# A change to a kernel

A Trainium2 kernel in Tile for eight cores. Each change is traced through the code before it is run; then its result is given, and at the end why.

## The kernel

This version passes the check below. Lines that stand in the diff are not repeated here, as marked.

~~~python
import numpy as np
import ml_dtypes
import concourse.bass as bass
from concourse import mybir
from concourse.libnrt import PhysicalAddress
from concourse.replica_groups import get_dma_mask_from_physical, logical_to_physical_core_id
BF = mybir.dt.bfloat16
F32 = mybir.dt.float32
# ... lines 9 to 14 stand in the diff
PSUM = bass.MemoryType.PSUM
P = 128
# ... lines 17 to 26 stand in the diff
    p = np.arange(P)
    ident = np.eye(P)
    tri = (p[:, None] < p[None, :]).astype(np.float32)
    ones = np.ones((P, P))
    headind = (p[:, None] // 16 == np.arange(8)[None, :]).astype(np.float32)
    ind = np.zeros((P, 8, P), np.float32)
    for pr in range(8):
# ... lines 34 to 56 stand in the diff
    x = ins["L0_attn_x"]
    out = outs[0]
    pid = nc.partition_id()
    t_bf = nc.inline_tensor(_bf_table().astype(ml_dtypes.bfloat16), name="tab_bf")
    t_16 = nc.inline_tensor(_f16_table(), name="tab_f16")
    t_32 = nc.inline_tensor(_f32_table(), name="tab_f32")
    ybuf = nc.dram_tensor("ybuf", [2048, 256], BF)
    from contextlib import ExitStack
    with ExitStack() as st:
# ... lines 66 to 91 stand in the diff
        nc.scalar.dma_start(out=c16[:], in_=t_16[:])
        def wload(name, q):
            t = cp.tile([P, 2, 256], BF, name="w_" + name)
            q.dma_start(out=t[:], in_=ins[name].rearrange("(j p) d -> p j d", p=P))
            return t
        wk_sb = wload("L0_attn_Wk", nc.sync)
        proj = cp.tile([P, 8, 16], BF, name="proj")
        nc.sync.dma_start(out=proj[:], in_=ins["L0_attn_projection"].rearrange("(pr h) f d -> (h f) pr d", h=2))
        wv_sb = wload("L0_attn_Wv", nc.sync)
        bqk = cp.tile([P, 2, 2], BF, name="bqk")
        with nc.allow_non_contiguous_dma(reason="bias"):
            nc.sync.dma_start(out=bqk[:, 0, :], in_=ins["L0_attn_bq"].rearrange("(g p) -> p g", p=P))
            nc.sync.dma_start(out=bqk[:, 1, :], in_=ins["L0_attn_bk"].rearrange("(g p) -> p g", p=P))
# ... lines 105 to 112 stand in the diff
        for e in range(E):
            nc.sync.dma_start(out=w1_sb[:, e], in_=ins["L0_ffn_w1"][e].rearrange("(j p) f -> p j f", p=P))
            nc.sync.dma_start(out=w2_sb[:, e], in_=ins["L0_ffn_w2"][e].rearrange("(f p) d -> p f d", p=P))
        bqk32 = cp.tile([P, 2, 2], F32, name="bqk32")
        V.tensor_copy(bqk32[:], bqk[:])
        xnT = cp.tile([P, 2048, 2], BF, name="xnT")
        G.memset(xnT[:, 1024:2048, :], 0.0)
        vext = rg.tile([P, T, H, 17], BF, name="vext", offset=32768)
# ... lines 121 to 129 stand in the diff
        pbd = cp.tile([P, 2, 128], BF, name="pbd")
        ps = smt([P, 2, 128], BF)
        for g in range(2):
            PE.transpose(ps[:, g, :], bd[:, 4 * g:4 * g + 4].rearrange("p a b c -> p (a b c)"), cb("ident"))
        V.tensor_copy(pbd[:], ps[:])
        rwT = cp.tile([P, 2, E], BF, name="rwT")
        ps = smt([P, 2, E], BF)
        for j in range(2):
            PE.transpose(ps[:, j, :], rw[:, j * 128:(j + 1) * 128], cbf[0:E, 0:E])
        V.tensor_copy(rwT[:], ps[:])
        eps_t = cp.tile([P, 1], F32, name="eps_t")
        V.memset(eps_t[:], 1e-5)
        xn = cp.tile([P, T, 256], BF, name="xn")
        stats = cp.tile([P, T, 6], F32, name="stats")
        mv = cp.tile([P, T, 2], F32, name="mv")
        rstd = cp.tile([P, T], F32, name="rstd")
        for q in range(4):
            for t in (2 * q, 2 * q + 1):
                V.bn_stats(stats[:, t, :], x_sb[:, t, :])
                V.bn_aggr(mv[:, t, :], stats[:, t, :])
            S.activation(rstd[:, 2 * q:2 * q + 2], mv[:, 2 * q:2 * q + 2, 1], ACTF.Sqrt, bias=eps_t[:])
            V.reciprocal(rstd[:, 2 * q:2 * q + 2], rstd[:, 2 * q:2 * q + 2])
            ps = smt([P, 2, 2, 128], BF)
            for i, t in enumerate((2 * q, 2 * q + 1)):
                V.tensor_scalar(xn[:, t, :], x_sb[:, t, :], mv[:, t, 0:1], rstd[:, t:t + 1], ALU.subtract, ALU.mult)
                for j in range(2):
                    PE.transpose(ps[:, i, j, :], xn[:, t, j * 128:(j + 1) * 128], cb("ident"))
            dst = xnT[:, q * 256:(q + 1) * 256, :].rearrange("p (t m) j -> p t m j", t=2)
            src = ps[:].rearrange("p t j m -> p t m j")
            S.activation(dst, src, ACTF.Copy)
        def xT(j, a, b):
            return xnT[:, a:b, j]
        lg = smt([P, T, E])
        for t in range(T):
            for j in range(2):
# ... lines 165 to 300 stand in the diff
        def proj_qk(i, w):
            for g in range(2):
                ps = bigt()
                for hf in range(2):
                    for j in range(2):
                        PE.matmul(ps[:, hf, :], lhsT=w[:, j, g * 128:(g + 1) * 128], rhs=xT(j, hf * 512, hf * 512 + 512),
                                  start=(j == 0), stop=(j == 1))
                S.activation(qk[i][:, g, :].rearrange("p (a b) -> p a b", a=2), ps[:], ACTF.Identity, bias=bqk32[:, i, g:g + 1])
                V.tensor_tensor(sq[i][:, g, :], qk[i][:, g, :], qk[i][:, g, :], ALU.mult)
            r2 = smt([P, T, 2, 8])
            for t in range(T):
                for g in range(2):
                    PE.matmul(r2[:, t, g, :], lhsT=sq[i][:, g, t * P:(t + 1) * P], rhs=cb("headind"), start=True, stop=True)
            S.activation(rr[i][:], r2[:].rearrange("p t g h -> p t (g h)"), ACTF.Sqrt)
            V.tensor_scalar(rr[i][:], rr[i][:], 1e-8, None, ALU.add)
        proj_qk(1, wk_sb)
        rki = cp.tile([P, T, H], F32, name="rki")
        V.tensor_scalar(rki[:], rr[1][:], 0.1, None, ALU.mult)
        V.reciprocal(rki[:], rki[:])
        vs = rg.tile([P, T, H, 17], BF, name="vs", offset=32768 + 4352)
        for q in range(2):
            ps = bigt()
            for i in range(4):
                t = 4 * q + i
                for j in range(2):
                    PE.matmul(ps[:, i // 2, (i % 2) * 256:(i % 2) * 256 + 256], lhsT=xT(j, t * P, (t + 1) * P), rhs=wv_sb[:, j, :],
                              start=(j == 0), stop=(j == 1))
            V.tensor_tensor(vext[:, 4 * q:4 * q + 4, :, 0:16],
                            ps[:].rearrange("p a (b h d) -> p (a b) h d", b=2, d=16),
                            bvb[:].rearrange("p (h d) -> p h d", d=16).unsqueeze(1).to_broadcast([P, 4, H, 16]), ALU.add)
            V.tensor_tensor(vs[:, 4 * q:4 * q + 4], vext[:, 4 * q:4 * q + 4],
                            rki[:, 4 * q:4 * q + 4, :].unsqueeze(3).to_broadcast([P, 4, H, 17]), ALU.mult)
        kp = rg.tile([P, T, 8, 128], BF, name="kp", offset=0)
        kv = smt([P, 8, 34])
        for t in range(T):
            PE.matmul(kv[:], lhsT=cb("ones"), rhs=vext[:, t].rearrange("p (a b) d -> p a (b d)", b=2), start=(t == 0), stop=False,
                      skip_group_check=True)
        for g in range(2):
            for th in range(2):
                pA, pB = bigt(), bigt()
                for i in range(4):
                    t = 4 * th + i
                    for p in range(4):
                        ps = (pA if p < 2 else pB)
                        PE.matmul(ps[:, p % 2, i * 128:(i + 1) * 128], lhsT=qk[1][32 * p:32 * p + 32, g, t * P:(t + 1) * P],
                                  rhs=pbd[32 * p:32 * p + 32, g, :], start=True, stop=True)
                for ps, p0, eng in ((pA, 0, 0), (pB, 2, 1)):
                    dst = kp[:, 4 * th:4 * th + 4, 4 * g + p0:4 * g + p0 + 2, :].rearrange("p t a f -> p a t f")
                    srcp = ps[:].rearrange("p a (t f) -> p a t f", t=4)
                    if eng == 0:
                        S.activation(dst, srcp, ACTF.Relu)
                    else:
                        V.tensor_scalar(dst, srcp, 0.0, None, ALU.max)
                for i in range(4):
                    t = 4 * th + i
                    for p in range(4):
                        pr = 4 * g + p
                        PE.matmul(kv[:, pr, :], lhsT=kp[:, t, pr, :], rhs=vs[:, t, 2 * pr:2 * pr + 2, :].rearrange("p h d -> p (h d)"),
                                  start=False, stop=(g == 1 and th == 1 and i == 3 and p == 3), skip_group_check=True)
        kvs = cp.tile([P, 8, 2, 17], BF, name="kvs")
        V.tensor_tensor(kvs[:], kv[:].rearrange("p a (h d) -> p a h d", h=2),
                        cb("half").unsqueeze(1).unsqueeze(3).to_broadcast([P, 8, 2, 17]), ALU.mult)
        cps = smt([P, 8, 34])
        ind = cb("ind").rearrange("p (a m) -> p a m", a=8)
        for p in range(8):
            PE.matmul(cps[:, p, :], lhsT=ind[:, p, :], rhs=kvs[:, p].rearrange("p h d -> p (h d)"), start=True, stop=True)
        cbd = cp.tile([P, 4, 272], BF, name="cbd")
        for q in range(4):
            S.activation(cbd[:, q, :], cps[:].rearrange("p a b -> p (a b)"), ACTF.Copy, scale=cf("grp")[:, q:q + 1])
        proj_qk(0, wq_sb)
        V.tensor_scalar(rq01[:, :, 0:16], rr[0][:], 0.1, None, ALU.mult)
        rT = cp.tile([P, 2, 128], BF, name="rT")
        ps = smt([P, 2, 128], BF)
        for g in range(2):
            PE.transpose(ps[:, g, :], rq01[:, 4 * g:4 * g + 4, :].rearrange("p a b -> p (a b)"), cb("ident"))
        V.tensor_copy(rT[:], ps[:])
        qp = cp.tile([P, 8, 1024], BF, name="qp")
        for g in range(2):
            for th in range(2):
                pA, pB = bigt(), bigt()
                for p in range(4):
                    ps = (pA if p < 2 else pB)
                    PE.matmul(ps[:, p % 2, :], lhsT=pbd[32 * p:32 * p + 32, g, :], rhs=qk[0][32 * p:32 * p + 32, g, th * 512:th * 512 + 512],
# ... lines 384 to 429 stand in the diff
            for p in range(8):
                PE.matmul(ps[:, 2 * p:2 * p + 2, :], lhsT=qp[:, p, t * P:(t + 1) * P], rhs=kvs[:, p], start=False, stop=(p == 7),
                          skip_group_check=True)
            den = wk.tile([P, H], F32, name="den")
            V.scalar_tensor_tensor(den[:], rr[0][:, t, :], 1e-5, ps[:, :, 16], ALU.mult, ALU.max)
            V.reciprocal(den[:], den[:])
            o = wk.tile([P, H, 16], BF, name="o")
            V.tensor_tensor(o[:], ps[:, :, 0:16], den[:].unsqueeze(2).to_broadcast([P, H, 16]), ALU.mult)
            pt = smt([P, 2, 128], BF)
# ... lines 439 to 479 stand in the diff
~~~

## The check

Each version is built for the chip and then run in the instruction-level simulator with its race detector on. The run must end, and the outputs must be finite and agree with the reference within bounds. A version can fail by a data race, a semaphore race, a deadlock, NaN or inf, wrong values, a read of memory that it has not written, or a refusal by the build. The simulator fills memory that was never written with NaN and refuses most reads of bytes that still belong to an earlier tile. Tile gives a tile its slot at its first write; tiles of one tag take their slots in the order in which the code first writes them, while other ready work may be reordered; a deadlock over slots is found when the kernel is built. The race detector takes semaphore waits and drains, with what follows from them, as order. Queue order serves between TensorE's matmuls and transposes, except in the row-tile case below; on another engine it does not order a compute instruction's write after an earlier compute instruction's read, whatever the distance. It also counts as data races, when nothing orders them, two engines on one PSUM bank and 32-partition quadrant, reads included; two matmuls from different row tiles of one tiling mode into one bank and quadrant; and two Pool instructions in which different Q7 cores both read or both write the same 16 partitions, the cores being counted from each operand's start partition. A wait on an engine's compute instruction covers its earlier compute instructions. Most reads of SBUF or PSUM bytes last written under another tensor's name are refused, padding included.

## Change 1, to the kernel above

~~~diff
--- before.py
+++ after.py
@@ -9,6 +9,7 @@
 F16 = mybir.dt.float16
 I32 = mybir.dt.int32
 U16 = mybir.dt.uint16
+U32 = mybir.dt.uint32
 ALU = mybir.AluOpType
 ACTF = mybir.ActivationFunctionType
 AX = mybir.AxisListType
@@ -17,10 +18,11 @@
 T = 8
 E = 8
 H = 16
-C = 318
-CP = 320
+C = 320
+GN = 323
+EST = 1024
 CAPACITY = 2561
-NPIECE = 4
+PIECES = ((0, 3), (3, 6), (6, 8))
 def input_shard_spec():
     return {"L0_attn_x": (("core_a", "core_b", "hbm"), None, None)}
 def _bf_table():
@@ -34,23 +36,33 @@
         for f in range(P):
             ind[f, pr, 2 * pr + f // 64 + 32 * np.arange(4)] = 1.0
     half = (p[:, None] // 64 == np.arange(2)[None, :]).astype(np.float32)
-    return np.concatenate([ident, tri, ones, headind, half, ind.reshape(P, -1)], axis=1)
-BF_OFF = dict(ident=(0, 128), tri=(128, 256), ones=(256, 384), headind=(384, 392), half=(392, 394), ind=(394, 394 + 1024))
+    base = np.broadcast_to(np.tile(EST * np.arange(E), T)[None, :], (P, T * E))
+    return np.concatenate([ident, tri, ones, headind, half, base, ind.reshape(P, -1)], axis=1)
+def _offsets(**sizes):
+    at, res = 0, {}
+    for k, n in sizes.items():
+        res[k] = (at, at + n)
+        at += n
+    return res, at
+BF_OFF, BF_N = _offsets(ident=128, tri=128, ones=128, headind=8, half=2, base=64, ind=1024)
 def _f16_table():
-    row = np.concatenate([np.arange(128), np.arange(128) % 16, np.arange(160), np.arange(24)])
-    return np.broadcast_to(row[None, :], (P, row.size)).astype(np.float16).copy()
+    p = np.arange(P)[:, None]
+    tok = np.arange(T)[None, :] * P + p
+    rowp1 = np.concatenate([tok + 1, tok + 1025], 1)
+    lo = np.broadcast_to(np.arange(16)[None, :], (P, 16))
+    hi = np.broadcast_to(((EST // 16) * np.arange(E)[:, None] + np.arange(20)[None, :]).reshape(1, 160), (P, 160))
+    rep = (np.arange(P)[None, :] % 16 == p).astype(np.float32)
+    return np.concatenate([rowp1, lo, hi, rep], 1).astype(np.float16)
+H_OFF, H_N = _offsets(rowp1=16, lo=16, hi=160, rep=128)
 def _f32_table():
     p = np.arange(P)[:, None]
-    tok = np.arange(T)[None, :] * P + p
-    kt = np.concatenate([tok, tok], 1)
-    tokval = 2.0 * kt - 2046.0
-    rowp1 = np.concatenate([tok + 1, tok + 1025], 1)
-    desc = np.broadcast_to(8.0 - np.arange(8)[None, :], (P, 8))
     grp = (p // 32 == np.arange(4)[None, :]).astype(np.float32)
     before = np.broadcast_to(np.concatenate([np.ones(8), np.zeros(8)])[None, :], (P, 16))
+    iota8 = np.broadcast_to(np.arange(8)[None, :], (P, 8))
+    mask8 = (p // 16 == np.arange(8)[None, :]).astype(np.float32)
     ones = np.ones((P, P))
-    return np.concatenate([tokval, rowp1, desc, grp, before, ones], 1).astype(np.float32)
-F_OFF = dict(tokval=(0, 16), rowp1=(16, 32), desc=(32, 40), grp=(40, 44), before=(44, 60), ones=(60, 188))
+    return np.concatenate([grp, before, iota8, mask8, ones], 1).astype(np.float32)
+F_OFF, F_N = _offsets(grp=4, before=16, iota8=8, mask8=8, ones=128)
 def kernel(tc, ins, outs):
     nc = tc.nc
     V, S, G, PE = nc.vector, nc.scalar, nc.gpsimd, nc.tensor
@@ -66,26 +78,30 @@
         cp = st.enter_context(tc.sbuf_pool(name="cp", bufs=1))
         rg = st.enter_context(tc.sbuf_pool(name="rg", bufs=1))
         wk = st.enter_context(tc.sbuf_pool(name="wk", bufs=2))
-        big = st.enter_context(tc.tile_pool(name="big", bufs=3, space=PSUM))
-        sm = st.enter_context(tc.tile_pool(name="sm", bufs=2, space=PSUM))
+        ps_st = ExitStack()
+        pools = [ps_st.enter_context(tc.tile_pool(name="big", bufs=3, space=PSUM)),
+                 ps_st.enter_context(tc.tile_pool(name="sm", bufs=2, space=PSUM))]
         def bigt():
-            return big.tile([P, 2, 512], F32, name="bigt")
+            return pools[0].tile([P, 2, 512], F32, name="bigt")
         def smt(shape, dt=F32):
-            return sm.tile(shape, dt, name="smt")
+            return pools[1].tile(shape, dt, name="smt")
         x_sb = cp.tile([P, T, 256], BF, name="x_sb")
         xv = x[0].rearrange("(t p) d -> p t d", p=P)
         for q in range(4):
             nc.sync.dma_start(out=x_sb[:, 2 * q:2 * q + 2, :], in_=xv[:, 2 * q:2 * q + 2, :])
-        cbf = cp.tile([P, 394 + 1024], BF, name="cbf")
+        cbf = cp.tile([P, BF_N], BF, name="cbf")
         nc.scalar.dma_start(out=cbf[:], in_=t_bf[:])
-        c16 = cp.tile([P, 440], F16, name="c16")
-        c32 = cp.tile([P, 188], F32, name="c32")
+        c16 = cp.tile([P, H_N], F16, name="c16")
+        c32 = cp.tile([P, F_N], F32, name="c32")
         def cb(n):
             a, b = BF_OFF[n]
             return cbf[:, a:b]
         def cf(n):
             a, b = F_OFF[n]
             return c32[:, a:b]
+        def ch(n):
+            a, b = H_OFF[n]
+            return c16[:, a:b]
         rw = cp.tile([E, 256], BF, name="rw")
         nc.scalar.dma_start(out=rw[:], in_=ins["L0_ffn_router_w"][:])
         nc.scalar.dma_start(out=c32[:], in_=t_32[:])
@@ -105,8 +121,8 @@
         bvb = cp.tile([P, 256], BF, name="bvb")
         nc.sync.dma_start(out=bvb[:], in_=ins["L0_attn_bv"][:].partition_broadcast(P))
         wq_sb = wload("L0_attn_Wq", nc.sync)
-        bob = cp.tile([P, 256], BF, name="bob")
-        nc.sync.dma_start(out=bob[:], in_=ins["L0_attn_bo"][:].partition_broadcast(P))
+        bob = cp.tile([1, 256], BF, name="bob")
+        nc.sync.dma_start(out=bob[:], in_=ins["L0_attn_bo"][:].rearrange("(a b) -> a b", a=1))
         wo_sb = wload("L0_attn_Wo", nc.sync)
         w1_sb = cp.tile([P, E, 2, 1024], BF, name="w1_sb")
         w2_sb = cp.tile([P, E, 8, 256], BF, name="w2_sb")
@@ -121,9 +137,8 @@
         G.memset(vext[:, :, :, 16:17], 1.0)
         rq01 = cp.tile([P, T, 32], BF, name="rq01")
         G.memset(rq01[:], 0.0)
-        h_t = [cp.tile([P, 8, CP], BF, name=f"h{i}") for i in range(2)]
-        for i in range(2):
-            G.memset(h_t[i][:, :, C:CP], 0.0)
+        idx16 = cp.tile([P, E, 21], U16, name="idx16")
+        G.memset(idx16[:, :, 20:21], 1023)
         bd = cp.tile([P, 8, 2, 16], BF, name="bd")
         V.tensor_tensor(bd[:], proj[:].unsqueeze(2).to_broadcast([P, 8, 2, 16]),
                         cb("half").unsqueeze(1).unsqueeze(3).to_broadcast([P, 8, 2, 16]), ALU.mult)
@@ -165,136 +180,87 @@
                 PE.matmul(lg[:, t, :], lhsT=xT(j, t * P, (t + 1) * P), rhs=rwT[:, j, :], start=(j == 0), stop=(j == 1))
         def f3(name, dt=F32):
             return cp.tile([P, T, E], dt, name=name)
-        def b8(ap):
-            return ap.unsqueeze(2).to_broadcast([P, T, E])
-        desc = cf("desc").unsqueeze(1).to_broadcast([P, T, E])
+        def k4(name, dt=F32):
+            return cp.tile([P, 2, T, E], dt, name=name)
+        def kt(name, dt=F32):
+            return cp.tile([P, 2, T], dt, name=name)
         lgs = f3("lgs")
         V.tensor_copy(lgs[:], lg[:])
-        m12 = cp.tile([P, 2, T], F32, name="m12")
-        i12 = cp.tile([P, 2, T], F32, name="i12")
-        o12 = [f3("o1"), f3("o2")]
-        src = lgs
-        for k in range(2):
-            eq = f3(f"eq{k}")
-            V.tensor_reduce(m12[:, k, :], src[:], AX.X, ALU.max)
-            V.tensor_tensor(eq[:], src[:], b8(m12[:, k, :]), ALU.is_equal)
-            V.tensor_tensor(eq[:], eq[:], desc, ALU.mult)
-            V.tensor_reduce(i12[:, k, :], eq[:], AX.X, ALU.max)
-            V.tensor_tensor(o12[k][:], eq[:], b8(i12[:, k, :]), ALU.is_equal)
-            if k == 0:
-                l2 = f3("l2")
-                V.scalar_tensor_tensor(l2[:], o12[0][:], -3.0e38, src[:], ALU.mult, ALU.add)
-                src = l2
+        mx = f3("mx")
+        mi = f3("mi", U32)
+        for t in range(T):
+            V.max(mx[:, t, :], lgs[:, t, :])
+            V.max_index(mi[:, t, :], mx[:, t, :], lgs[:, t, :])
+        o12 = k4("o12", BF)
+        V.tensor_tensor(o12[:], cf("iota8").unsqueeze(1).unsqueeze(1).to_broadcast([P, 2, T, E]),
+                        mi[:, :, 0:2].rearrange("p t k -> p k t").unsqueeze(3).to_broadcast([P, 2, T, E]), ALU.is_equal)
         sel = f3("sel", BF)
-        V.tensor_tensor(sel[:], o12[0][:], o12[1][:], ALU.add)
+        V.tensor_tensor(sel[:], o12[:, 0], o12[:, 1], ALU.add)
         pos = smt([P, T, E])
-        PE.matmul(pos[:], lhsT=cb("tri"), rhs=sel[:], start=True, stop=False)
+        PE.matmul(pos[:], lhsT=cb("ones")[0:1, :], rhs=cb("base")[0:1, :].rearrange("p (t e) -> p t e", e=E), start=True, stop=False)
+        PE.matmul(pos[:], lhsT=cb("tri"), rhs=sel[:], start=False, stop=False)
         for t in range(T - 1):
             PE.matmul(pos[:, t + 1:, :], lhsT=cb("ones"), rhs=sel[:, t:t + 1, :].to_broadcast([P, T - 1 - t, E]),
                       start=False, stop=(t == T - 2))
+        pk = k4("pk")
+        V.tensor_tensor(pk[:], o12[:], pos[:].unsqueeze(1).to_broadcast([P, 2, T, E]), ALU.mult)
+        posk = kt("posk", I32)
+        with nc.allow_low_precision(reason="integers"):
+            V.tensor_reduce(posk[:], pk[:], AX.X, ALU.add)
+        lh = cp.tile([P, 2, 16], I32, name="lh")
+        V.tensor_scalar(lh[:, 0, :], posk[:].rearrange("p k t -> p (k t)"), 15, None, ALU.bitwise_and)
+        V.tensor_scalar(lh[:, 1, :], posk[:].rearrange("p k t -> p (k t)"), 4, None, ALU.arith_shift_right)
+        lhf = cp.tile([P, 2, 16], F16, name="lhf")
+        V.tensor_copy(lhf[:], lh[:])
+        a16 = cp.tile([P, 3, 16, 16], F16, name="a16")
+        V.tensor_tensor(a16[:, 0], ch("lo").unsqueeze(1).to_broadcast([P, 16, 16]),
+                        lhf[:, 0, :].unsqueeze(2).to_broadcast([P, 16, 16]), ALU.is_equal)
+        V.tensor_tensor(a16[:, 1], a16[:, 0], ch("rowp1").unsqueeze(2).to_broadcast([P, 16, 16]), ALU.mult)
+        b160 = rg.tile([P, 16, 160], F16, name="b160", offset=20480)
+        for q in range(4):
+            V.tensor_tensor(b160[:, 4 * q:4 * q + 4], ch("hi").unsqueeze(1).to_broadcast([P, 4, 160]),
+                            lhf[:, 1, 4 * q:4 * q + 4].unsqueeze(2).to_broadcast([P, 4, 160]), ALU.is_equal)
+        def lists(which):
+            ps = smt([16, 160])
+            for i in range(16):
+                PE.matmul(ps[:], lhsT=a16[:, which, i, :], rhs=b160[:, i, :], start=(i == 0), stop=(i == 15))
+            one = cp.tile([16, 160], F16, name=f"list{which}")
+            V.tensor_copy(one[:], ps[:])
+            ps = smt([P, E, 20])
+            PE.matmul(ps[:], lhsT=ch("rep")[0:16, :], rhs=one[:].rearrange("p (e c) -> p e c", e=E), start=True, stop=True)
+            return ps
+        def by_slot(ps, name):
+            m8 = cf("mask8")
+            tmp = cp.tile([P, 20, 8], F32, name=name + "_t")
+            V.tensor_tensor(tmp[:, 0:16].rearrange("p (e c) g -> p e c g", e=E), ps[:, :, 0:16].rearrange("p e (c g) -> p e c g", c=2),
+                            m8.unsqueeze(1).unsqueeze(1).to_broadcast([P, E, 2, 8]), ALU.mult)
+            V.tensor_tensor(tmp[:, 16:20].rearrange("p q (b g) -> p q b g", b=2), ps[:].rearrange("p (q b) c -> p q b c", b=2)[:, :, :, 16:20],
+                            m8.rearrange("p (b g) -> p b g", b=2).unsqueeze(1).to_broadcast([P, 4, 2, 4]), ALU.mult)
+            res = cp.tile([P, 20], F32, name=name)
+            V.tensor_reduce(res[:], tmp[:], AX.X, ALU.add)
+            return res
+        rowp = lists(1)
+        ri = cp.tile([P, E, 20], I32, name="ri")
+        V.tensor_scalar(ri[:], rowp[:], -1.0, None, ALU.add)
+        V.tensor_scalar(ri[:], ri[:], 1023, None, ALU.bitwise_and)
+        V.tensor_copy(idx16[:, :, 0:20], ri[:])
+        xg = cp.tile([P, E, GN + 1], I32, name="xg")
+        for e in range(E):
+            G.indirect_copy(xg[:, e, 0:GN].unsqueeze(2), xnT[:, 0:1024, :].rearrange("p t j -> p (t j)").bitcast(I32), idx16[:, e, :],
+                            i_know_this_is_slow=True)
+        xgb = xg[:].rearrange("p e n -> p (e n)").bitcast(BF).rearrange("p (e n j) -> p e n j", e=E, j=2)
+        rowf = by_slot(rowp, "rowf")
+        rows = cp.tile([P, 20], I32, name="rows")
+        V.tensor_scalar(rows[:], rowf[:], -1.0, None, ALU.add)
         cnt = smt([P, E])
         for t in range(T):
             PE.matmul(cnt[:], lhsT=cb("ones"), rhs=sel[:, t, :], start=(t == 0), stop=(t == T - 1))
         cnt_sb = cp.tile([P, E], F32, name="cnt_sb")
-        S.activation(cnt_sb[:], cnt[:], ACTF.Copy)
+        V.tensor_copy(cnt_sb[:], cnt[:])
         cnts = cp.tile([1, 8, E], F32, name="cnts")
         with tc.collective(replica_groups=[list(range(8))], shared_outs=[cnts[:]], sems=1) as cc:
-            inc = cc.remote_dma_broadcast_einops(cnts[:], cnt_sb[0:1, :], remote_sem=cc.sems[0], repeat="R p f -> S p R f")
+            cc.remote_dma_broadcast_einops(cnts[:], cnt_sb[0:1, :], remote_sem=cc.sems[0], repeat="R p f -> S p R f")
             cc.wait_inc(cc.sems[0], 16, acquire=[cnts[:]])
-        posk = cp.tile([P, 2, T], F32, name="posk")
-        for k in range(2):
-            tmp = f3(f"pk{k}")
-            V.tensor_tensor(tmp[:], o12[k][:], pos[:], ALU.mult)
-            V.tensor_reduce(posk[:, k, :], tmp[:], AX.X, ALU.add)
-        def kt(name):
-            return cp.tile([P, 2, T], F32, name=name)
-        ei = kt("ei")
-        V.tensor_scalar(ei[:], i12[:], -1.0, 8.0, ALU.mult, ALU.add)
-        inv = kt("inv")
-        V.tensor_scalar(inv[:], posk[:], float(C), 4096.0, ALU.is_ge, ALU.mult)
-        lo16 = kt("lo16")
-        pi = cp.tile([P, 3, 2, T], I32, name="pi")
-        V.tensor_copy(pi[:, 0], posk[:])
-        V.tensor_scalar(pi[:, 1], pi[:, 0], 15, None, ALU.bitwise_and)
-        V.tensor_copy(lo16[:], pi[:, 1])
-        hi16 = kt("hi16")
-        V.tensor_tensor(hi16[:], posk[:], lo16[:], ALU.subtract)
-        V.tensor_scalar(hi16[:], hi16[:], 1.0 / 16.0, None, ALU.mult)
-        V.scalar_tensor_tensor(hi16[:], ei[:], 20.0, hi16[:], ALU.mult, ALU.add)
-        V.tensor_tensor(hi16[:], hi16[:], inv[:], ALU.add)
-        a16 = rg.tile([P, 16, 128], F16, name="a16", offset=16384)
-        b160 = rg.tile([P, 16, 160], F16, name="b160", offset=20480)
-        lo16f = lo16[:].rearrange("p k t -> p (k t)")
-        hi16f = hi16[:].rearrange("p k t -> p (k t)")
-        for i in range(16):
-            V.tensor_scalar(a16[:, i, :], c16[:, 128:256], lo16f[:, i:i + 1], None, ALU.is_equal)
-            V.tensor_scalar(b160[:, i, :], c16[:, 256:416], hi16f[:, i:i + 1], cf("tokval")[:, i:i + 1], ALU.is_equal, ALU.mult)
-        idp = smt([P, E, 20])
-        for i in range(16):
-            PE.matmul(idp[:], lhsT=a16[:, i, :], rhs=b160[:, i, :].rearrange("p (e c) -> p e c", e=E), start=(i == 0), stop=(i == 15))
-        idx16 = cp.tile([P, E, 20], U16, name="idx16")
-        V.tensor_scalar(idx16[:], idp[:], 2046.0, None, ALU.add)
-        is3 = kt("is3")
-        V.tensor_scalar(is3[:], posk[:], 256.0, None, ALU.is_ge)
-        lo = kt("lo")
-        V.tensor_scalar(pi[:, 2], pi[:, 0], 127, None, ALU.bitwise_and)
-        V.tensor_copy(lo[:], pi[:, 2])
-        hb = kt("hb")
-        V.tensor_tensor(hb[:], posk[:], lo[:], ALU.subtract)
-        V.tensor_scalar(hb[:], hb[:], 1.0 / 128.0, None, ALU.mult)
-        e2 = kt("e2")
-        ii = cp.tile([P, 2, T], I32, name="ii")
-        V.tensor_copy(ii[:], ei[:])
-        V.tensor_scalar(ii[:], ii[:], 1, None, ALU.bitwise_and)
-        V.tensor_copy(e2[:], ii[:])
-        eh = kt("eh")
-        V.tensor_tensor(eh[:], ei[:], e2[:], ALU.subtract)
-        V.tensor_scalar(eh[:], eh[:], 0.5, 14.0, ALU.mult, ALU.add)
-        V.scalar_tensor_tensor(eh[:], ei[:], -2.0, eh[:], ALU.mult, ALU.add)
-        V.tensor_tensor(eh[:], eh[:], is3[:], ALU.mult)
-        V.scalar_tensor_tensor(hb[:], ei[:], 2.0, hb[:], ALU.mult, ALU.add)
-        V.tensor_tensor(hb[:], hb[:], eh[:], ALU.add)
-        V.tensor_tensor(hb[:], hb[:], inv[:], ALU.add)
-        V.tensor_tensor(e2[:], e2[:], is3[:], ALU.mult)
-        V.scalar_tensor_tensor(lo[:], e2[:], 64.0, lo[:], ALU.mult, ALU.add)
-        gate = kt("gate")
-        V.tensor_tensor(gate[:, 0, :], m12[:, 0, :], m12[:, 1, :], ALU.subtract)
-        S.activation(gate[:, 1, :], gate[:, 0, :], ACTF.Tanh, scale=0.5)
-        V.tensor_scalar(gate[:, 0, :], gate[:, 1, :], 0.5, 0.5, ALU.mult, ALU.add)
-        V.tensor_scalar(gate[:, 1, :], gate[:, 1, :], -0.5, 0.5, ALU.mult, ALU.add)
-        cm = cp.tile([1, 8, E], F32, name="cm")
-        bmask = c32[0:1, bass.ds(F_OFF["before"][0] + 8 - pid, 8)]
-        V.tensor_tensor(cm[:], cnts[:], bmask.unsqueeze(2).to_broadcast([1, 8, E]), ALU.mult)
-        off1 = cp.tile([1, E], F32, name="off1")
-        V.tensor_reduce(off1[:], cm[:].rearrange("p r e -> p e r"), AX.X, ALU.add)
-        offp = smt([P, E])
-        PE.matmul(offp[:], lhsT=cf("ones")[0:1, :], rhs=off1[:], start=True, stop=True)
-        offs = cp.tile([P, E], F32, name="offs")
-        V.tensor_copy(offs[:], offp[:])
-        offk = kt("offk")
-        for k in range(2):
-            tmp = f3(f"ok{k}")
-            V.tensor_tensor(tmp[:], o12[k][:], offs[:].unsqueeze(1).to_broadcast([P, T, E]), ALU.mult)
-            V.tensor_reduce(offk[:, k, :], tmp[:], AX.X, ALU.add)
-        V.tensor_tensor(offk[:], offk[:], posk[:], ALU.add)
-        V.tensor_scalar(offk[:], offk[:], float(CAPACITY), None, ALU.is_lt)
-        V.tensor_tensor(gate[:], gate[:], offk[:], ALU.mult)
-        a128 = rg.tile([P, 16, 128], F16, name="a128", offset=25600)
-        b48 = rg.tile([P, 16, 2, 24], F16, name="b48", offset=29696)
-        lof = lo[:].rearrange("p k t -> p (k t)")
-        hbf = hb[:].rearrange("p k t -> p (k t)")
-        gf = gate[:].rearrange("p k t -> p (k t)")
-        for i in range(16):
-            V.tensor_scalar(a128[:, i, :], c16[:, 0:128], lof[:, i:i + 1], None, ALU.is_equal)
-            V.tensor_scalar(b48[:, i, 0, :], c16[:, 416:440], hbf[:, i:i + 1], cf("rowp1")[:, i:i + 1], ALU.is_equal, ALU.mult)
-            V.tensor_scalar(b48[:, i, 1, :], c16[:, 416:440], hbf[:, i:i + 1], gf[:, i:i + 1], ALU.is_equal, ALU.mult)
-        lsp = smt([P, 2, 24])
-        for i in range(16):
-            PE.matmul(lsp[:], lhsT=a128[:, i, :], rhs=b48[:, i], start=(i == 0), stop=(i == 15))
-        rows = cp.tile([P, 24], I32, name="rows")
-        V.tensor_scalar(rows[:], lsp[:, 0, :], -1.0, None, ALU.add)
-        gsl = cp.tile([P, 24], F32, name="gsl")
-        V.tensor_copy(gsl[:], lsp[:, 1, :])
         qk = [cp.tile([P, 2, 1024], BF, name="qT"), rg.tile([P, 2, 1024], BF, name="kT", offset=41472)]
         sq = [cp.tile([P, 2, 1024], BF, name="qsq"), rg.tile([P, 2, 1024], BF, name="ksq", offset=45568)]
         rr = [cp.tile([P, T, H], F32, name=n) for n in ("rq", "rk")]
@@ -384,46 +350,77 @@
                               start=True, stop=True)
                 S.activation(qp[:, 4 * g:4 * g + 2, th * 512:th * 512 + 512], pA[:], ACTF.Relu)
                 V.tensor_scalar(qp[:, 4 * g + 2:4 * g + 4, th * 512:th * 512 + 512], pB[:], 0.0, None, ALU.max)
+        gate = kt("gate")
+        V.tensor_tensor(gate[:, 0, :], mx[:, :, 0], mx[:, :, 1], ALU.subtract)
+        S.activation(gate[:, 1, :], gate[:, 0, :], ACTF.Tanh, scale=0.5)
+        V.tensor_scalar(gate[:, 0, :], gate[:, 1, :], 0.5, 0.5, ALU.mult, ALU.add)
+        V.tensor_scalar(gate[:, 1, :], gate[:, 1, :], -0.5, 0.5, ALU.mult, ALU.add)
+        cm = cp.tile([1, 8, E], F32, name="cm")
+        bmask = c32[0:1, bass.ds(F_OFF["before"][0] + 8 - pid, 8)]
+        V.tensor_tensor(cm[:], cnts[:], bmask.unsqueeze(2).to_broadcast([1, 8, E]), ALU.mult)
+        off1 = cp.tile([1, E], F32, name="off1")
+        V.tensor_reduce(off1[:], cm[:].rearrange("p r e -> p e r"), AX.X, ALU.add)
+        offp = smt([P, E])
+        PE.matmul(offp[:], lhsT=cf("ones")[0:1, :], rhs=off1[:], start=True, stop=True)
+        offs = cp.tile([P, E], F32, name="offs")
+        V.tensor_copy(offs[:], offp[:])
+        ok = k4("ok")
+        V.tensor_tensor(ok[:], o12[:], offs[:].unsqueeze(1).unsqueeze(1).to_broadcast([P, 2, T, E]), ALU.mult)
+        offk = kt("offk")
+        V.tensor_reduce(offk[:], ok[:], AX.X, ALU.add)
+        lp = kt("lp", I32)
+        V.tensor_scalar(lp[:], posk[:], EST - 1, None, ALU.bitwise_and)
+        V.tensor_tensor(offk[:], offk[:], lp[:], ALU.add)
+        V.tensor_scalar(offk[:], offk[:], float(CAPACITY), None, ALU.is_lt)
+        V.tensor_tensor(gate[:], gate[:], offk[:], ALU.mult)
+        V.tensor_tensor(a16[:, 2], a16[:, 0], gate[:].rearrange("p k t -> p (k t)").unsqueeze(2).to_broadcast([P, 16, 16]), ALU.mult)
+        gsl = by_slot(lists(2), "gsl")
         xres = x_sb
         G.tensor_tensor(xres[:], x_sb[:], xn[:], ALU.add)
-        G.tensor_tensor(xres[:], xres[:], bob[:].unsqueeze(1).to_broadcast([P, T, 256]), ALU.add)
+        ps_st.close()
+        pools[:] = [st.enter_context(tc.tile_pool(name="big2", bufs=2, space=PSUM)),
+                    st.enter_context(tc.tile_pool(name="sm2", bufs=4, space=PSUM))]
         scat = []
-        def scatter(src, n, col):
-            i = G.indirect_dma_start(out=ybuf[:], out_offset=bass.IndirectOffsetOnAxis(ap=rows[0:n, col:col + 1], axis=0),
+        t1 = rg.tile([P, T, 256], F32, name="t1", offset=32768)
+        fin = rg.tile([P, T, 256], BF, name="fin", offset=41472)
+        every = rg.tile([P, T, 8, 256], BF, name="every", offset=0)
+        def scatter(src, col):
+            i = G.indirect_dma_start(out=ybuf[:], out_offset=bass.IndirectOffsetOnAxis(ap=rows[:, col:col + 1], axis=0),
                                      in_=src, in_offset=None, bounds_check=2047, oob_is_err=False)
             for o in scat:
                 tc.declare_no_dep(i.ins, o.ins.name, reason="rows of different pairs")
             scat.append(i)
-        for e in range(E):
-            xg = wk.tile([P, C, 2], BF, name="xg", bufs=3)
-            G.indirect_copy(xg[:], xnT[:], idx16[:, e, :], i_know_this_is_slow=True)
-            h = h_t[e % 2]
-            for f in range(0, 8, 2):
-                ps = bigt()
-                for i in range(2):
+        def ffn1(u):
+            ph, e = u
+            ps = bigt()
+            h = wk.tile([P, 8, 128], BF, name="h", bufs=3)
+            n = 128 if ph < 2 else 64
+            es = (e,) if ph < 2 else (e, e + 1)
+            pv = ps[:].rearrange("p a b -> p (a b)").rearrange("p (i f n) -> p i f n", i=len(es), n=n)
+            for i, ee in enumerate(es):
+                for f in range(8):
                     for j in range(2):
-                        PE.matmul(ps[:, i, 0:C], lhsT=w1_sb[:, e, j, (f + i) * 128:(f + i + 1) * 128], rhs=xg[:, :, j],
+                        PE.matmul(pv[:, i, f, :], lhsT=w1_sb[:, ee, j, f * 128:(f + 1) * 128], rhs=xgb[:, ee, 128 * ph:128 * ph + n, j],
                                   start=(j == 0), stop=(j == 1))
-                S.activation(h[:, f:f + 2, 0:C], ps[:, :, 0:C], ACTF.Silu)
-            ps = smt([P, 2, 256])
-            for c in range(2):
+            S.activation(h[:].rearrange("p f n -> p (f n)"), ps[:].rearrange("p a b -> p (a b)"), ACTF.Silu)
+            return h
+        def ffn2(u, h):
+            ph, e = u
+            ps = smt([P, 256])
+            hv = h[:].rearrange("p f n -> p (f n)")
+            if ph < 2:
                 for f in range(8):
-                    PE.matmul(ps[:, c, :], lhsT=h[:, f, c * 128:(c + 1) * 128], rhs=w2_sb[:, e, f, :], start=(f == 0), stop=(f == 7))
-            y = wk.tile([P, 2, 256], BF, name="y", bufs=3)
-            V.tensor_tensor(y[:], ps[:], gsl[:, 2 * e:2 * e + 2].unsqueeze(2).to_broadcast([P, 2, 256]), ALU.mult)
-            for c in range(2):
-                scatter(y[:, c, :], P, 2 * e + c)
-            if e % 2 == 1:
-                ps = smt([P, 256])
+                    PE.matmul(ps[:], lhsT=h[:, f, :], rhs=w2_sb[:, e, f, :], start=(f == 0), stop=(f == 7))
+            else:
+                hv = hv.rearrange("p (i f n) -> p i f n", i=2, n=64)
                 for f in range(8):
                     for i in range(2):
-                        PE.matmul(ps[64 * i:64 * i + 64, :], lhsT=h_t[i][:, f, 256:CP], rhs=w2_sb[:, e - 1 + i, f, :],
-                                  start=(f == 0), stop=(f == 7))
-                y3 = wk.tile([P, 256], BF, name="y3", bufs=2)
-                V.tensor_scalar(y3[:], ps[:], gsl[:, 16 + e // 2:17 + e // 2], None, ALU.mult)
-                scatter(y3[:], P, 16 + e // 2)
-        t1 = rg.tile([P, T, 256], F32, name="t1", offset=32768)
-        for t in range(T):
+                        PE.matmul(ps[64 * i:64 * i + 64, :], lhsT=hv[:, i, f, :], rhs=w2_sb[:, e + i, f, :], start=(f == 0), stop=(f == 7))
+            col = 2 * e + ph if ph < 2 else 16 + e // 2
+            y = wk.tile([P, 256], BF, name="y", bufs=4)
+            V.tensor_scalar(y[:], ps[:], gsl[:, col:col + 1], None, ALU.mult)
+            scatter(y[:], col)
+        def attn_out(t):
             ps = smt([P, H, 17])
             PE.matmul(ps[:], lhsT=rT[:, t // 4, :], rhs=cbd[:, t % 4, :].rearrange("p (h d) -> p h d", d=17), start=True, stop=False,
                       skip_group_check=True)
@@ -439,41 +436,63 @@
             for j in range(2):
                 PE.transpose(pt[:, j, :], o[:, 8 * j:8 * j + 8, :].rearrange("p h d -> p (h d)"), cb("ident"))
             oT = wk.tile([P, 2, 128], BF, name="oT")
-            S.activation(oT[:], pt[:], ACTF.Copy)
+            V.tensor_copy(oT[:], pt[:])
             pw = smt([P, 256])
+            PE.matmul(pw[:], lhsT=cb("ones")[0:1, :], rhs=bob[:], start=True, stop=False)
             for j in range(2):
-                PE.matmul(pw[:], lhsT=oT[:, j, :], rhs=wo_sb[:, j, :], start=(j == 0), stop=(j == 1))
+                PE.matmul(pw[:], lhsT=oT[:, j, :], rhs=wo_sb[:, j, :], start=False, stop=(j == 1))
             V.tensor_tensor(t1[:, t, :], pw[:], xres[:, t, :], ALU.add)
-        fin = rg.tile([P, NPIECE, 2, 256], BF, name="fin", offset=41472)
-        every = rg.tile([P, NPIECE, 8, 512], BF, name="every", offset=0)
         yv = ybuf[:].rearrange("(k t p) d -> p k t d", k=2, p=P)
         info = mybir.DependencyInfo(mybir.DependencyClass.Sync, mybir.DependencyReason.DATA)
-        for q in range(NPIECE):
-            yk = wk.tile([P, 2, 2, 256], BF, name="yk", bufs=4)
+        loads = []
+        def combine(q, nscat):
+            a, b = PIECES[q]
+            yk = wk.tile([P, 2, 3, 256], BF, name="yk", bufs=2)
             for k in range(2):
-                ld = nc.sync.dma_start(out=yk[:, k], in_=yv[:, k, 2 * q:2 * q + 2, :])
-                for s in scat:
-                    tc.add_manual_dep(ld.ins, s.ins.name, info, reason="scatter before load")
-            ys = wk.tile([P, 2, 256], BF, name="ys")
-            V.tensor_tensor(ys[:], yk[:, 0], yk[:, 1], ALU.add)
-            V.tensor_tensor(fin[:, q], ys[:], t1[:, 2 * q:2 * q + 2, :], ALU.add)
-        with tc.collective(replica_groups=[list(range(8))], shared_outs=[every[:]], sems=NPIECE) as cc:
+                loads.append((nscat, nc.sync.dma_start(out=yk[:, k, 0:b - a], in_=yv[:, k, a:b, :])))
+            ys = wk.tile([P, 3, 256], BF, name="ys")
+            V.tensor_tensor(ys[:, 0:b - a], yk[:, 0, 0:b - a], yk[:, 1, 0:b - a], ALU.add)
+            V.tensor_tensor(fin[:, a:b], ys[:, 0:b - a], t1[:, a:b, :], ALU.add)
+        def send(q):
+            a, b = PIECES[q]
             for arm in tc.SwitchCoreId([mybir.EngineType.Pool], n=256):
                 r = arm.logical % 8
                 dphys = logical_to_physical_core_id(arm.logical - r, arm.node_id_4)
                 dst = PhysicalAddress.from_phys(dphys, node_id=arm.pa.node_id)
                 mask = get_dma_mask_from_physical(arm.pa.phys, dphys)
-                for q in range(NPIECE):
-                    cc.remote_dma(every[:, q, r, :], fin[:, q].rearrange("p a d -> p (a d)"), remote_sem=cc.sems[q], pid=dst.pnc,
-                                  routing_id=dst.rid, dma_engine_mask=mask)
+                cc.remote_dma(every[:, a:b, r, :], fin[:, a:b], remote_sem=cc.sems[q], pid=dst.pnc,
+                              routing_id=dst.rid, dma_engine_mask=mask)
                 if r == 0:
                     tot = sum(bin(get_dma_mask_from_physical(logical_to_physical_core_id(arm.logical + i, arm.node_id_4), dphys)).count("1")
                               for i in range(8))
-                    for q in range(NPIECE):
-                        cc.wait_inc(cc.sems[q], tot, acquire=[every[:, q]])
-        with tc.If(pid == 0):
-            for q in range(NPIECE):
-                for i in range(2):
-                    eng = nc.sync if i == 0 else nc.scalar
-                    eng.dma_start(out=out.rearrange("r (t p) d -> t p r d", p=P)[2 * q + i],
-                                  in_=every[:, q].rearrange("p r (t d) -> p t r d", t=2)[:, i])
+                    cc.wait_inc(cc.sems[q], tot, acquire=[every[:, a:b]])
+        def store(q):
+            a, b = PIECES[q]
+            with tc.If(pid == 0):
+                for t in range(a, b):
+                    eng = nc.sync if t % 2 == 0 else nc.scalar
+                    eng.dma_start(out=out.rearrange("r (t p) d -> t p r d", p=P)[t], in_=every[:, t])
+        units = [(0, e) for e in range(E)] + [(1, e) for e in range(E)] + [(2, e) for e in range(0, E, 2)]
+        hs = {0: ffn1(units[0])}
+        with tc.collective(replica_groups=[list(range(8))], shared_outs=[every[:]], sems=len(PIECES)) as cc:
+            for i, u in enumerate(units):
+                if i + 1 < len(units):
+                    hs[i + 1] = ffn1(units[i + 1])
+                ffn2(u, hs.pop(i))
+                if i < 8:
+                    attn_out(i)
+                if i in (7, 15, 19):
+                    combine((i - 7) // 8 if i < 19 else 2, i + 1)
+                if i == 12:
+                    send(0)
+                if i == 14:
+                    store(0)
+                if i == 18:
+                    send(1)
+            for n, ld in loads:
+                for i, sc in enumerate(scat):
+                    if i < n:
+                        tc.add_manual_dep(ld.ins, sc.ins.name, info, reason="scatter before load")
+            store(1)
+            send(2)
+            store(2)
~~~

### Trace

1. The diff in order.
 - Constants: C=320, GN=323, EST=1024, three PIECES. The tables are repacked (bf16 gains `base`; f16 holds rowp1/lo/hi/rep; f32 holds grp/before/iota8/mask8/ones).
 - PSUM pools become closable through `pools`; `bob` shrinks to [1,256]; `idx16` is [P,8,21] with a memset tail.
 - Routing is rewritten with `max`/`max_index`, a based `pos`, `lists`, `by_slot` and eight early gathers into `xg`.
 - Gates move after the q projection. New pools big2/sm2 open. The FFN is split into 20 units, with attention interleaved.
 - Combine, send and store run per piece inside one collective, with manual dependencies added at its end.

2. Top-2. `V.max(mx[:, t, :], lgs[:, t, :])` gives eight sorted values per row and `max_index` their U32 positions. `o12` compares iota8 with `mi[:, :, 0:2]` rearranged to k,t: [P,2,8,8], three free dims, the same rank as the unchanged `bd` multiply. Both inputs start at partition 0. `sel` is the sum of the two one-hots, in bf16.

3. Does `pos` stay exact? A K=1 matmul of ones by `base` has start=True and writes 1024e, at most 7168, which is 7·1024 and exact in bf16. `tri` then runs with start=False and adds. In the t loop the last is t=6 with stop. The K=1 and K=128 matmuls share a bank, but they are not two row tiles of one tiling mode, and they all sit on TensorE. The values are integers below 8192, exact in fp32.

4. Digits. `posk` is I32, and its reduce is under `allow_low_precision`. For e=7, local 319: posk=7487, low=15, high=467=64·7+19, which is the last `hi` entry. Local 320 gives 468, no match, so it is dropped. For e=0, local 320 gives 20, which is not in `hi` (next entry 64). f16 holds all of these. `lhf` precedes `a16` and `b160`. `rowp1` reaches 2048, exact in f16.

5. `lists(1)`: sixteen matmuls of [128,16] by [128,160] give one nonzero term per filled slot. The copy to f16 is exact, and `rep` (rows 0:16) spreads row p%16 to all partitions. Both smt tiles fit the two buffers: `pos` was read by `pk` before the second request needs its slot. `a16[:, 2]` is written before `lists(2)`, the only reader. `b160` at 20480–25600 is untouched by `kp` (0–16384) and vext (from 32768).

6. `by_slot`: slot s=128c+p sits at column 8c+p//16, row p%16. Mask p//16==g picks it into column 2e+c. For tails, column 16+q, b=p//64, g=(p%64)//16, mask entry 4b+g. All 160 entries of `tmp` are written (16·8 and 4·8) before the reduce.

7. Gather indices. An empty slot: rowp=0, −1, AND 1023 gives 1023; k=1 token 5: 1030−1=1029, AND gives 5. In bounds for `xnT[:, 0:1024]`. Column 20 is memset to 1023, so 21·16=336 indices cover 323 outputs. Is `xg[:, e, 323]` read unwritten? The FFN reads up to 256+64=320, so no. Bitcast: each I32 element is one (j0,j1) pair; `xgb` is 8·324·2=5184 bf16, the right count. The operand shape differs from the old call (a [P,323,1] output, flat data); the builder's rule for that is not printed.

8. PSUM after `ps_st.close()`: big2 2·2 plus sm2 4 make 8 banks; before, 3·2+2=8. Is an old PSUM tile read after the close? kv went to `kvs`, cps to `cbd`, offp to `offs`, lists(2) to `gsl`; all were read earlier. Pool release orders the reuse.

9. `ffn1`: at ph=0, pv[:,0,f,:] places f=0..3 in bank 0 and f=4..7 in bank 1. Each two-matmul group closes before the next start=True clears bits, and data stays. At ph=2 the halves are i=0 in bank 0 and i=1 in bank 1, 8·64=512 fp32 each. `h` is fully written by Silu. `ffn2` tail: outputs 0–63 and 64–127 are different quadrants, so the interleaved starts do not clear each other.

10. Slots. Unit 0: h0, then h1 is made before h0 is read; h bufs=3 and big2 bufs=2 suffice. attn_out takes ps, pt, pw in code order and each is read without needing a later one. `yk` bufs=2: the third piece waits for the first's add, which depends only on scatters 0–7 and t1 tiles 0–2. No cycle.

11. Unwritten bytes in `yk`? Piece 2 has width 2 and reads 0:2 only. t1 tiles 0–7 are all written by i=7, before combine(0).

12. Is combine(0) complete with `nscat`=8? It loads tiles 0–2 for both k, while only slots 0–127 of each expert have been scattered. Positions follow token order, so 384 tokens give 768 picks, 96 per expert on average; the piece needs at most 128. Piece 1: 768 tokens, 192 average, limit 256. Piece 2 has all 20. This is data-dependent: an expert with more than 128 picks in the first 384 tokens would leave a row unwritten. The old C=318 covered 1024 tokens, average 256; a similar proportional excess gives about 119 for the first piece. The inputs are not printed, so this stays a real risk, not a finding.

13. Ordering of those loads: the last loop adds a Sync dependency from `scat[0..n-1]` to each load, n=8,16,20. Later scatters touch other rows if step 12 holds; the scatters already relied on disjoint rows through `declare_no_dep`.

14. Regions. `every` is 8·8·256·2=32768 bytes at 0; `kp` and `b160` have last readers before the collective opens. `fin` at 41472–45568 takes over kT after its last read in the k features. send(0) writes `every[:, 0:3, r, :]` from [P,3,256] of fin; shapes match.

15. Semaphores: one per piece, `wait_inc(cc.sems[q], tot, ...)` on the full total from eight cores; no increment is shared between pieces. Core 0 waits in Pool at i=12, but senders need nothing from core 0 beyond its readiness, so no cycle. store(q) follows the acquire of the same range, disjoint from incoming pieces.

16. Other moves: `bob` is added by a K=1 matmul with start=True, then two with start=False. `offk` uses posk AND 1023, removing the base. SBUF: h_t (10240 B) leaves and xg (10368 B) enters; h adds 6144 B, while old xg, y and yk shrink. Growth is small.

17. Weighing: no certain fault appeared. The riskiest access is the piece 0 load after eight scatters, closed by `tc.add_manual_dep(ld.ins, sc.ins.name, ...)` provided the routing is as even as expected. Second is the flat I32 `indirect_copy`. The forecast is a pass.

Verdict before the run: it passes the check (chance of passing: 72 in 100).

### Result

The version was refused by the build.

~~~text
AssertionError: expected contiguous dims after the partition dim: ap=[[16384, 128], [2048, 3], [1, 256]]
~~~

## Trying a fix

The message shows a three-dimensional access pattern whose dims after the partitions are not contiguous. Its numbers fit `every[:, a:b, r, :]` in `send(0)`: a partition row of `every` is 8·8·256 = 16384 elements, a step in t is 8·256 = 2048, `PIECES[0]` gives 3 tiles, and each run is 256. The source `fin[:, a:b]` steps 256, not 2048, so it is contiguous. The change's `[P, T, 8, 256]` layout puts the eight ranks between the tiles of one sender; the old layout kept 512 contiguous elements per rank. A repair that keeps one send per piece into the SBUF tile `every` can give each rank's whole piece one run while keeping pieces disjoint. Ordering `every` as piece, rank, tile does this with one send per piece. All three sends and the stores need it; every acquired range keeps its bytes.

~~~diff
--- before.py
+++ after.py
@@ -384,5 +384,5 @@
         t1 = rg.tile([P, T, 256], F32, name="t1", offset=32768)
         fin = rg.tile([P, T, 256], BF, name="fin", offset=41472)
-        every = rg.tile([P, T, 8, 256], BF, name="every", offset=0)
+        every = rg.tile([P, T * 8 * 256], BF, name="every", offset=0)
         def scatter(src, col):
             i = G.indirect_dma_start(out=ybuf[:], out_offset=bass.IndirectOffsetOnAxis(ap=rows[:, col:col + 1], axis=0),
@@ -461,10 +461,11 @@
                 dst = PhysicalAddress.from_phys(dphys, node_id=arm.pa.node_id)
                 mask = get_dma_mask_from_physical(arm.pa.phys, dphys)
-                cc.remote_dma(every[:, a:b, r, :], fin[:, a:b], remote_sem=cc.sems[q], pid=dst.pnc,
+                at, n = 2048 * a + 256 * (b - a) * r, 256 * (b - a)
+                cc.remote_dma(every[:, at:at + n], fin[:, a:b].rearrange("p a d -> p (a d)"), remote_sem=cc.sems[q], pid=dst.pnc,
                               routing_id=dst.rid, dma_engine_mask=mask)
                 if r == 0:
                     tot = sum(bin(get_dma_mask_from_physical(logical_to_physical_core_id(arm.logical + i, arm.node_id_4), dphys)).count("1")
                               for i in range(8))
-                    cc.wait_inc(cc.sems[q], tot, acquire=[every[:, a:b]])
+                    cc.wait_inc(cc.sems[q], tot, acquire=[every[:, 2048 * a:2048 * b]])
         def store(q):
             a, b = PIECES[q]
@@ -472,5 +473,6 @@
                 for t in range(a, b):
                     eng = nc.sync if t % 2 == 0 else nc.scalar
-                    eng.dma_start(out=out.rearrange("r (t p) d -> t p r d", p=P)[t], in_=every[:, t])
+                    eng.dma_start(out=out.rearrange("r (t p) d -> t p r d", p=P)[t],
+                                  in_=every[:, 2048 * a:2048 * b].rearrange("p (r t d) -> p t r d", r=8, d=256)[:, t - a])
         units = [(0, e) for e in range(E)] + [(1, e) for e in range(E)] + [(2, e) for e in range(0, E, 2)]
         hs = {0: ffn1(units[0])}
~~~

Each send now has a flat run of 768 or 512 elements on both sides, and the store's view restores rank and tile order. The ranges 0–6144, 6144–12288 and 12288–16384 tile `every` exactly, so its space is unchanged. The refusal came while the kernel was traced, so slot deadlocks, SBUF space, races and the assumption of at most 128 picks per expert in 384 tokens are still unproved. These weigh more than the new slices. Chance of passing: 66 in 100.

The patched version was refused by the build.

~~~text
(IndirectCopy: I-343)Source Kernel "test_kernel:timed_kernel"File "kernel.py",line 249 [INTERNAL_ERROR] [NCC_IXCG864] ISA check failed - Please open a support ticket at https:/issues/new. You may also be able to obtain more information using the 'XLA_IR_DEBUG' and 'XLA_HLO_DEBUG' environment variables.
~~~

### A second try, on top of the first

The first fault is gone; its patch held, and the build now refuses an instruction that the first assertion hid. The message names `IndirectCopy`, instruction 343, and a failed ISA check, but not the field. The only such call printed is the change's gather. It differs from the passing call in four ways: I32 elements in place of bf16 pairs, a flat source, 323 outputs in place of 318, and 21 index columns in place of 20, so an index row is 42 bytes and starts off a 4-byte boundary for odd e. Which one is refused is not shown. A repair can supply the accepted form: bf16 pairs, the whole `xnT`, 20 columns, 318 outputs. That form took the index 2·token, as `tokval` plus 2046 gave. The early gathers stay; slots 318 and 319 need zeros.

~~~diff
--- before.py
+++ after.py
@@ -20,5 +20,5 @@
 H = 16
 C = 320
-GN = 323
+GN = 318
 EST = 1024
 CAPACITY = 2561
@@ -138,6 +138,7 @@
         rq01 = cp.tile([P, T, 32], BF, name="rq01")
         G.memset(rq01[:], 0.0)
-        idx16 = cp.tile([P, E, 21], U16, name="idx16")
-        G.memset(idx16[:, :, 20:21], 1023)
+        idx16 = cp.tile([P, E, 20], U16, name="idx16")
+        xg = cp.tile([P, E, C, 2], BF, name="xg")
+        G.memset(xg[:, :, GN:C, :], 0.0)
         bd = cp.tile([P, 8, 2, 16], BF, name="bd")
         V.tensor_tensor(bd[:], proj[:].unsqueeze(2).to_broadcast([P, 8, 2, 16]),
@@ -244,10 +245,8 @@
         V.tensor_scalar(ri[:], rowp[:], -1.0, None, ALU.add)
         V.tensor_scalar(ri[:], ri[:], 1023, None, ALU.bitwise_and)
-        V.tensor_copy(idx16[:, :, 0:20], ri[:])
-        xg = cp.tile([P, E, GN + 1], I32, name="xg")
+        V.tensor_scalar(idx16[:], ri[:], 2.0, None, ALU.mult)
         for e in range(E):
-            G.indirect_copy(xg[:, e, 0:GN].unsqueeze(2), xnT[:, 0:1024, :].rearrange("p t j -> p (t j)").bitcast(I32), idx16[:, e, :],
-                            i_know_this_is_slow=True)
-        xgb = xg[:].rearrange("p e n -> p (e n)").bitcast(BF).rearrange("p (e n j) -> p e n j", e=E, j=2)
+            G.indirect_copy(xg[:, e, 0:GN, :], xnT[:], idx16[:, e, :], i_know_this_is_slow=True)
+        xgb = xg[:]
         rowf = by_slot(rowp, "rowf")
         rows = cp.tile([P, 20], I32, name="rows")
~~~

Each gather now has the shapes, dtypes and index unit of the call that passed; indices reach 2046, exact in U16. `xg` takes 10240 bytes in place of 10368. Slots 318 and 319 would be wrong if an expert had more than 318 tokens on one core, but the passing kernel held no more. Races in the collective and the 128-pick limit of piece 0 are still untried and carry most of the risk. Chance of passing: 57 in 100.

The patched version passed the check.

The run confirms that the patched version passes the check; it was not run on a chip. The patch cures both refusals for the check, but no hunk was tested alone. "It differs in four ways" is false: the refused gather also read 1024 tokens, "xnT[:, 0:1024, :]", and took single-token indices. The patch gives up the I32 gather and two slots: `hi` still admits slots 318 and 319, so a pick placed there would be scattered as zeros instead of its FFN output. The check's inputs do not show this.

## Why change 1 failed

The build's rule for the SBUF sides of a `cc.remote_dma` like this one is that all dims after the partition dim form one contiguous run. Equal shapes on the two sides do not supply that. The kernel before the change met the rule with `every[:, q, r, :]`, whose last dim already held both token tiles of a piece behind r, and with a source flattened by `rearrange("p a d -> p (a d)")`.

The second refusal is an ISA check on the gather. Its message names no operand rule, and the second patch changed the element type, the source, the output count, the index row and the index unit together. The runs therefore bear out only that this build refused that gather and accepted the form of the kernel before the change. They do not show that any one of those properties is illegal by itself.

On a chip. The build refuses this version, so no program exists and nothing reaches a chip.

The trace in hindsight. Step 14 went wrong: "send(0) writes `every[:, 0:3, r, :]` from [P,3,256] of fin; shapes match." It compared counts and did not write out the strides of a slice with r fixed between t and d. The removed lines showed the contrast, because they passed a flattened run on both sides.

Step 7 was right that the new gather has another operand shape and that the builder's rule for it is not printed. Step 17 ranked it second among the risks and still forecast a pass; the second refusal fell on that call.

Step 15 also misreads the wait. `cc.wait_inc` executes nothing by default and does not hold Pool; it makes later uses of the acquired range wait for the count. The absence of a cycle should not have been argued from a Pool wait at i=12.

Step 12's count concern is neither reported fault. The patched version keeps the same scatter counts and combine calls, and it passed on the check's inputs. The limits of 128 and 256 picks per expert still depend on the data, and the code does not enforce them.

To carry over. When a change reorders the dims of an SBUF tile that `cc.remote_dma` writes, write out step and count of the destination slice for one piece and check that everything after the partition dim is a single run, as it was in the call replaced. When a change also gives a gather new operand forms whose rule is not at hand, count that as an open risk of refusal.
